# A change to a kernel

A Trainium2 kernel in raw Bass. Each change is traced through the code before it is run; then its result is given, and at the end why.

## The inputs

The reference program's inputs, by name, type and shape:

~~~text
x: float32 [6250, 256]
src: int32 [200000]
dst: int32 [200000]
L0_gnn_W: float32 [256, 256]
L0_gnn_att_src: float32 [4, 64]
L0_gnn_att_dst: float32 [4, 64]
L0_mix_W_qkv: float32 [256, 768]
L0_mix_b_qkv: float32 [768]
L0_mix_W_out: float32 [256, 256]
L0_mix_b_out: float32 [256]
L0_ffn_Wr: float32 [256, 8]
L0_ffn_br: float32 [8]
L0_ffn_W1: float32 [8, 256, 256]
L0_ffn_b1: float32 [8, 256]
L0_ffn_g1: float32 [8, 256]
L0_ffn_be1: float32 [8, 256]
L0_ffn_m1: float32 [8, 256]
L0_ffn_v1: float32 [8, 256]
L0_ffn_W2: float32 [8, 256, 256]
L0_ffn_b2: float32 [8, 256]
L0_ffn_g2: float32 [8, 256]
L0_ffn_be2: float32 [8, 256]
L0_ffn_m2: float32 [8, 256]
L0_ffn_v2: float32 [8, 256]
L0_ffn_Wo: float32 [8, 256, 256]
L0_ffn_bo: float32 [8, 256]
~~~

## The kernel

This version passes the check below. Parts that the changes do not touch are left out, as marked.

~~~python
from contextlib import ExitStack
import numpy as np
import concourse.bass as bass
from concourse import mybir
ALU = mybir.AluOpType
ACT = mybir.ActivationFunctionType
AX = mybir.AxisListType.X
F32 = mybir.dt.float32
BF16 = mybir.dt.bfloat16
I32 = mybir.dt.int32
P = 128
N, D = 6250, 256
HEADS, HD = 4, 64
NB = -(-N // P)
NPAD = NB * P
EDGES = 200000
CH = 4
GE = CH * P
# ... lines 19 to 22 left out
NVT = 448
TT = NVT * CH // P
LROWS = NVT + 1
NODST = 7000
BIG = 1.0e34
HC = HD + 1
RW = HEADS * HC
TW = RW + HEADS
E, LN_EPS, BN_EPS, DIV_EPS, NORM_EPS = 8, 1e-5, 1e-3, 1e-7, 1e-12
# ... lines 32 to 36 left out
ONE = 1
C_ID, C_IOTA, C_VALID, C_GLAST, C_THR, C_W = 0, P, 2 * P, 2 * P + NB, 2 * P + NB + 1, 2 * P + NB + 2
def bc(ap, axis, n):
    a = ap.unsqueeze(axis)
    shape = list(a.shape)
    shape[axis] = n
    return a.to_broadcast(shape)
def chain(eng, sem):
    n = [0]
    def link(ins):
        n[0] += 1
        ins.then_inc(sem, 1)
        eng.wait_ge(sem, ONE + n[0])
    return link
def settle(eng, sem):
    eng.sem_inc(sem, 1)
class Mem:
    sems = []
    def __init__(self, nc, ctx):
        self.nc, self.ctx, self.counts = nc, ctx, []
    def sb(self, name, shape, dt=F32):
        return self.ctx.enter_context(self.nc.sbuf_tensor(name, shape, dt))
    def ps(self, name, shape, dt=F32):
        return self.ctx.enter_context(self.nc.psum_tensor(name, shape, dt))
    def sem(self, name):
        Mem.sems.append(self.nc.alloc_semaphore(name=name))
        return Mem.sems[-1]
    def count(self, name):
        self.counts.append(self.sem(name))
        return self.counts[-1]
    def start_counts(self, ahead=()):
        with self.nc.Block() as block:
            @block.gpsimd
            def _(pool):
                for c in self.counts:
                    pool.sem_inc(c, ONE)
                for c, n in ahead:
                    pool.sem_inc(c, n)
    @staticmethod
    def clear(nc):
# ... lines 77 to 83 stand in the diff
        row = m.sb("row", [1, NVT])
        blkf = m.sb("blkf", [1, NVT])
        base = m.sb("base", [1, NVT])
        brk = m.sb("brk_row", [1, NVT])
        pack = m.sb("pack", [1, NVT // 4])
        ones = m.sb("ones_l", [P, P])
        below = m.sb("below", [P, NG])
        cnt = m.sb("cnt", [P, 3])
# ... lines 92 to 104 stand in the diff
            "firsts_f", "first_bc", "idx_ready", "pen_t", "rows_ready", "rows_bc", "base_ready"))
# ... lines 106 to 112 stand in the diff
                sp.dma_start(K.cst[:], io["cst"]).then_inc(consts_in, 16)
                sp.dma_start(row[:], io["cst_row"]).then_inc(consts_in, 16)
                sp.dma_start(first_i[:], io["firsts"]).then_inc(first_in, 16)
                for name in ("src", "dst"):
                    sp.dma_start(dr[name][0:NG, :], io[name][0:NG, :]).then_inc(copied, 16)
                    sp.dma_start(dr[name][NG + NX:LROWS, :], io[name][NG + NX:LROWS, :]).then_inc(copied, 16)
                sp.wait_ge(gathered, 32)
                for k, name in enumerate(("src", "dst")):
                    sp.dma_start(dr[name][NG:NG + NX, :], xrows[1:1 + NX, k, :]).then_inc(extra_in, 16)
# ... lines 122 to 132 stand in the diff
                for k, name in enumerate(("src", "dst")):
                    pool.indirect_dma_start(xrows[:, k, :], None, io[name],
                                            bass.IndirectOffsetOnAxis(ap=gidx[:, 0:1], axis=0)).then_inc(gathered, 16)
            @block.tensor
            def _(pe):
                pe.wait_ge(ones_set, ONE + 1)
                pe.wait_ge(firsts_f, ONE + 1)
                pe.matmul(ps_row[:, 0:NG], ones[0:1, :], base[0:1, 0:NG], start=True, stop=True).then_inc(first_bc, 1)
                pe.wait_ge(idx_ready, ONE + 1)
                pe.transpose(ps_pen[0:1, 0:P], cnt[:, 2:3], K.cst[:, C_ID:C_ID + P]).then_inc(pen_t, 1)
# ... lines 143 to 153 stand in the diff
                dve.memset(ones[:], 1.0).then_inc(ones_set, 1)
                link(dve.memset(blkf[:], 0.0))
                dve.wait_ge(first_in, 16)
                dve.tensor_copy(base[0:1, 0:NG], first_i[:]).then_inc(firsts_f, 1)
                link(dve.tensor_scalar(first_i[:], first_i[:], 7, None, ALU.arith_shift_right))
                link(dve.tensor_copy(blkf[0:1, 0:NG], first_i[:]))
                dve.wait_ge(consts_in, 32)
                link(dve.tensor_copy(blkf[0:1, NG:NG + NX], row[0:1, NG:NG + NX]))
                link(dve.tensor_copy(K.cstb[:], K.cst[:, 0:2 * P]))
                dve.wait_ge(first_bc, ONE + 1)
                link(dve.tensor_scalar(below[:], ps_row[:, 0:NG], K.cst[:, C_THR:C_THR + 1], None, ALU.is_lt))
# ... lines 165 to 173 left out
                link(dve.memset(brk[0:1, 0:NVT:SV], 0.0))
                link(dve.tensor_scalar(brk[:], brk[:], -1.0, BIG, ALU.add, ALU.mult))
                dve.engine_nop().then_inc(rows_ready, 1)
                b4 = blkf[:].rearrange("p (a b) -> p a b", b=4)
                pk = pack[:].unsqueeze(2)
                link(dve.scalar_tensor_tensor(pk, b4[:, :, 3:4], 64.0, b4[:, :, 2:3], ALU.mult, ALU.add))
                link(dve.scalar_tensor_tensor(pk, pk, 64.0, b4[:, :, 1:2], ALU.mult, ALU.add))
                link(dve.scalar_tensor_tensor(K.blk[:].unsqueeze(2), pk, 64.0, b4[:, :, 0:1], ALU.mult, ALU.add))
                dve.wait_ge(rows_bc, ONE + 2)
                dve.tensor_copy(base_bc[:], ps_base[:, 0:NVT]).then_inc(base_ready, 1)
# ... lines 184 to 238 stand in the diff
                act.activation(std[:], bnp[:, 8:10, :], ACT.Sqrt).then_inc(std_ready, 1)
            @block.tensor
            def _(pe):
                pe.wait_ge(w_in, 12 * 16)
                for ch in range(2):
                    for kh in range(2):
                        pe.transpose(ps[ch][:, kh * P:(kh + 1) * P],
                                     wqkv[:, kh, 2 * D + ch * P:2 * D + (ch + 1) * P],
                                     K.cst[:, C_ID:C_ID + P]).then_inc(turned, 1)
                pe.wait_ge(wvt_ready, ONE + 2)
                for mh in range(2):
                    for ch in range(2):
                        pe.matmul(ps[2][:, mh * D:(mh + 1) * D], wvt[:, ch, mh, :], wout[:, ch, :],
                                  start=(ch == 0), stop=(ch == 1)).then_inc(wvo, 1)
                pe.wait_ge(bvr_ready, ONE + 1)
                for ch in range(2):
                    pe.matmul(ps[3][:, 0:D], bvr[:, ch, :], wout[:, ch, :],
                              start=(ch == 0), stop=(ch == 1)).then_inc(bvw, 1)
            @block.vector
            def _(dve):
                link = chain(dve, dch)
                dve.wait_ge(w_in, 12 * 16)
                for kh in range(2):
                    for a in range(2):
                        link(dve.tensor_tensor(prod[:, a, :], K.wcat[:, kh, 0:D], att[:, a, :], ALU.mult))
                    for a in range(2):
                        link(dve.tensor_reduce(K.wcat[:, kh, D + 4 * a:D + 4 * a + 4],
                                               prod[:, a, :].rearrange("p (h c) -> p h c", c=HD), AX, ALU.add))
                for i in range(2):
                    link(dve.tensor_reduce(mean[:, 3 * i:3 * i + 2], wqkv[:, :, i * D:(i + 1) * D], AX, ALU.add))
                    link(dve.tensor_reduce(mean[:, 3 * i + 2:3 * i + 3], bqkv[:, i * D:(i + 1) * D], AX, ALU.add))
                link(dve.tensor_scalar(mean[:], mean[:], 1.0 / D, None, ALU.mult))
                for i, (w, b) in enumerate(((K.wq, K.bq), (K.wk, K.bk))):
                    for kh in range(2):
                        link(dve.tensor_scalar(w[:, kh, :], wqkv[:, kh, i * D:(i + 1) * D],
                                               mean[:, 3 * i + kh:3 * i + kh + 1], None, ALU.subtract))
                    link(dve.tensor_scalar(b[:], bqkv[:, i * D:(i + 1) * D],
                                           mean[:, 3 * i + 2:3 * i + 3], None, ALU.subtract))
                dve.tensor_copy(bvr[:], bc(bvc[:], 2, P)).then_inc(bvr_ready, 1)
                link(dve.tensor_scalar(bnp[:, 8:10, :], bnp[:, 8:10, :], BN_EPS, None, ALU.add))
# ... lines 279 to 281 left out
                link(dve.tensor_tensor(K.bns[:], bnp[:, 2:4, :], std[:], ALU.mult))
                link(dve.tensor_tensor(bnp[:, 0:2, :], bnp[:, 0:2, :], bnp[:, 6:8, :], ALU.subtract))
                link(dve.tensor_tensor(bnp[:, 0:2, :], bnp[:, 0:2, :], K.bns[:], ALU.mult))
                link(dve.tensor_tensor(K.bnb[:], bnp[:, 0:2, :], bnp[:, 4:6, :], ALU.add))
                dve.wait_ge(turned, ONE + 4)
                for ch in range(2):
                    dve.tensor_copy(wvt[:, ch, :, :], ps[ch][:, 0:D].rearrange("p (a b) -> p a b", b=P)).then_inc(wvt_ready, 1)
                dve.wait_ge(wvo, ONE + 4)
                link(dve.tensor_copy(K.wvo[:], ps[2][:].rearrange("p (a b) -> p a b", b=D)))
                dve.wait_ge(bvw, ONE + 2)
                link(dve.tensor_copy(K.bvw[:], ps[3][:, 0:D]))
                link(dve.tensor_tensor(K.cb[:], K.bvw[:], bout[:], ALU.add))
def project(nc, io, dr, K):
    with ExitStack() as ctx:
        m = Mem(nc, ctx)
# ... lines 297 to 310 left out
        att = m.sb("at_sb", [P, 2, D])
        ssb = m.sb("s_sb", [P, 8])
        ps_t = [m.ps(f"ps_xt{i}", [P, 512]) for i in range(2)]
        ps_p = [m.ps(f"ps_p{i}", [P, 512]) for i in range(2)]
        ps_k = [m.ps(f"ps_k{i}", [P, 512]) for i in range(2)]
        ps_a = m.ps("ps_a", [P, 512])
        ps_s = m.ps("ps_s", [P, 512])
        settled = m.count("settled_p")
        x_in, xnt_stored, rows_stored = ([m.sem(f"{n}{q}") for q in range(2)] for n in ("x_in", "xnt_stored", "rows_stored"))
        (set_, stats_d, aggr_d, var_d, std_d, rstd_d, xn_d, turned, xnt_d, proj_d, k_d, rows_d, kb_d, k2_d,
# ... lines 321 to 325 left out
        def pipeline(eng, front, back):
# ... lines 327 to 329 left out
            with eng.Fori(0, NI // 2) as i:
# ... lines 331 to 336 left out
        with nc.Block() as block:
            @block.sync
            def _(sp):
                def load(q, at):
                    sp.dma_start(x7[q][:], io["x"][bass.ds(at, IN_), :].rearrange("(j p) c -> p j c", p=P)).then_inc(x_in[q], 16)
                def store(q, i, f):
                    sp.wait_ge(xnt_d, ONE + i * (2 * IB) + (f + 1) * IB)
                    sp.dma_start(dr["xnt"][bass.ds(i * 2 + f, 1)].rearrange("o p c -> (o p) c"),
                                 xnt7[q][:].rearrange("p j k n -> p (j k n)")).then_inc(xnt_stored[q], 16)
                load(0, 0)
                load(1, IN_)
                store(0, 0, 0)
                with sp.Fori(0, (NI - 3) // 2) as i:
                    for q in range(2):
                        sp.wait_ge(xn_d, ONE + i * (2 * IB) + (q + 1) * IB)
                        load(q, i * (2 * IN_) + (q + 2) * IN_)
                        store(1 - q, i, q + 1)
                sp.wait_ge(xn_d, ONE + (NI - 2) * IB)
                load(0, (NI - 1) * IN_)
                store(1, 0, NI - 2)
                store(0, 0, NI - 1)
                for s in (xnt_stored, rows_stored):
                    for q in range(2):
                        sp.wait_ge(s[q], 16 + 16 * ((NI + 1 - q) // 2))
            @block.gpsimd
            def _(pool):
                pool.memset(k_acc[:], 0.0).then_inc(added, 1)
                pool.memset(kk_acc[:], 0.0).then_inc(added, 1)
                def back(q, t, u, ahead):
                    pool.wait_ge(kn_d, ONE + t(IB) + IB)
                    pool.wait_ge(added, ONE + t(2) + 2)
                    pool.tensor_tensor(k_acc[:], k_acc[:], k7[:], ALU.add).then_inc(added, 1)
                    pool.wait_ge(kk_d, ONE + t(IB) + IB)
                    pool.tensor_tensor(kk_acc[:], kk_acc[:], kk7[:], ALU.add).then_inc(added, 1)
                pipeline(pool, lambda q, t, u: None, back)
            @block.tensor
            def _(pe):
                pe.wait_ge(set_, ONE + 4)
                pe.matmul(ps_a[:, :], zeros[:, 0:P], zeros[:, :], start=True, stop=False, skip_group_check=True)
                def front(q, t, u):
                    for j in range(IB):
                        pe.wait_ge(xn_d, ONE + t(IB) + (j + 1))
                        pe.wait_ge(xnt_d, ONE + t(IB) + max(j - 1, 0))
                        for kh in range(2):
                            mm = pe.transpose(ps_t[j % 2][:, kh * P:(kh + 1) * P], xn7[q][:, j, kh * P:(kh + 1) * P],
                                              K.cst[:, C_ID:C_ID + P])
                        mm.then_inc(turned, 1)
                def back(q, t, u, ahead):
                    for j in range(IB):
# ... lines 386 to 392 left out
                        for kh in range(2):
                            mm = pe.matmul(ps_p[j % 2][:, 0:D + 2 * HEADS], xnt7[q][:, j, kh, :], K.wcat[:, kh, :],
# ... lines 395 to 402 left out
                    if ahead:
# ... lines 404 to 416 left out
            def _(act):
                def front(q, t, u):
                    act.wait_ge(var_d, ONE + t(1) + 1)
                    act.activation(var[:, 1, :], var[:, 0, :], ACT.Sqrt).then_inc(std_d, 1)
                def back(q, t, u, ahead):
                    for j in range(IB):
                        act.wait_ge(kb_d, ONE + t(IB) + (j + 1))
                        act.activation(k7[:, j, :], k7[:, j, :], ACT.Square, accum_out=ks7[:, 0, j:j + 1]).then_inc(k2_d, 1)
                        if j == 0:
                            act.wait_ge(rows_stored[q], u(16) + 16)
                            act.wait_ge(init_d, ONE + t(2))
                        act.wait_ge(proj_d, ONE + t(IB) + (j + 1))
                        act.copy(rows7[q][:, j, 0:RW].rearrange("p (h c) -> p h c", c=HC)[:, :, 0:HD],
                                 ps_p[j % 2][:, 0:D].rearrange("p (h c) -> p h c", c=HD))
                        act.copy(rows7[q][:, j, RW:RW + 2 * HEADS], ps_p[j % 2][:, D:D + 2 * HEADS]).then_inc(rows_d, 1)
                    act.wait_ge(rows_d, ONE + t(IB) + IB)
                    act.dma_start(dr["table"][bass.ds(t(IN_), IN_), :].rearrange("(j p) c -> p j c", p=P),
                                  rows7[q][:, :, 0:TW]).then_inc(rows_stored[q], 16)
                    act.wait_ge(added, ONE + t(2) + 2)
                    for j in range(IB):
                        act.wait_ge(kn_d, ONE + t(IB) + (j + 1))
                        act.activation(kk7[:, j, :], k7[:, j, :], ACT.Square).then_inc(kk_d, 1)
                        if j == 0 and ahead:
                            front(*ahead)
                pipeline(act, front, back)
                act.wait_ge(fin, ONE + 2)
                act.activation(ssb[:, 4:6], ssb[:, 2:4], ACT.Sqrt).then_inc(end_sq, 1)
            @block.vector
            def _(dve):
# ... lines 446 to 467 left out
                def turn(q, t, u):
                    dve.wait_ge(xnt_stored[q], u(16) + 16)
                    for j in range(IB):
                        dve.wait_ge(turned, ONE + t(IB) + (j + 1))
                        dve.tensor_copy(xnt7[q][:, j, :, :].rearrange("p k n -> p (k n)"), ps_t[j % 2][:, 0:2 * P]).then_inc(xnt_d, 1)
# ... lines 473 to 478 left out
                def back(q, t, u, ahead):
# ... lines 480 to 494 left out
                    dve.tensor_tensor(ks7[:, 1, :], ks7[:, 2, :], K.cst[:, bass.ds(t(IB) + C_VALID, IB)], ALU.mult).then_inc(r3_d, 1)
# ... lines 496 to 502 left out
                    at = bass.ds(t(IB), IB)
                    dve.tensor_copy(K.acc[:, at, :], rows7[q][:, :, 0:RW]).then_inc(init_d, 1)
                    dve.tensor_copy(K.state[:, at, :], rows7[q][:, :, RW:RW + 2 * HEADS]).then_inc(init_d, 1)
# ... lines 506 to 513 left out
                dve.tensor_copy(att[:], ps_a[:].rearrange("p (a b) -> p a b", b=D)).then_inc(fin, 1)
# ... lines 515 to 524 left out
def attend(nc, dr, K):
    with ExitStack() as ctx:
# ... lines 527 to 549 left out
        ps_t, ps_f, ps_m, ps_l = (m.ps(n, [P, 512]) for n in ("ps_at", "ps_f", "ps_m", "ps_l"))
        ps_o = [m.ps(f"ps_o{i}", [P, 2 * CH * P], BF16) for i in range(2)]
        ps_y = [m.ps(f"ps_y{i}", [P, 512]) for i in range(2)]
        got = [[m.sem(f"gathered{q}_{v}") for v in range(SV)] for q in range(2)]
        settled = m.count("settled_a")
        dl_in = [m.sem(f"dlist_in{q}") for q in range(2)]
# ... lines 556 to 577 left out
        with nc.Block() as block:
            @block.gpsimd
            def _(pool):
                for q in range(2):
                    pool.memset(idx[q][:], 0).then_inc(pool_i, 1)
                pool.wait_ge(pool_i, ONE + 2)
                def body(q, i, n):
                    pool.wait_ge(as_d, ONE + n(1))
                    pool.tensor_copy(idx[q][:], K.ix[:, bass.ds(n(SV * CH), SV * CH)]).then_inc(idx_d, 1)
                    pool.wait_ge(idx_d, ONE + n(1) + 1)
                    for v in range(SV):
                        pool.wait_ge(y_d, ONE + n(SV) + (v + 1))
                        pool.wait_ge(ya_d, ONE + n(SV) + (v + 1))
                        settle(pool, settled)
                        for j in range(CH):
                            c = v * CH + j
                            pool.indirect_dma_start(
                                xg[q][:, v, j, :], None, dr["table"],
                                bass.IndirectOffsetOnAxis(ap=idx[q][:, c:c + 1], axis=0)).then_inc(got[q][v], 16)
                steps(pool, body)
            @block.sync
            def _(sp):
                def body(q, i, n):
                    sp.wait_ge(dbig_d, ONE + n(1))
                    for h in range(HEADS):
                        sp.dma_start(dlist[q][h * SV:(h + 1) * SV, :],
                                     dr["dst"][bass.ds(n(SV), SV), :]).then_inc(dl_in[q], 16)
                steps(sp, body)
            @block.scalar
            def _(act):
                def body(q, i, n):
                    act.wait_ge(dl_in[q], i * (16 * HEADS) + 16 * HEADS)
                    act.wait_ge(step_d, ONE + n(2))
                    act.mul(dbig[:], dlist[q][:], BIG).then_inc(dbig_d, 1)
                    for v in range(SV):
                        act.wait_ge(got[q][v], i * (16 * CH) + 16 * CH)
                    act.wait_ge(at_d, ONE + n(CH))
                    act.copy(asrc[:], xg[q][:, :, :, RW:TW].rearrange("p v j h -> p j h v")).then_inc(as_d, 1)
                    act.wait_ge(look_d, ONE + n(1))
                    for p in range(SV // 2):
                        act.wait_ge(ho_d, ONE + n(SV // 2) + (p + 1))
                        act.copy(hot_t[:, 2 * p:2 * p + 2, :].rearrange("p v n -> p (v n)"), ps_o[p % 2][:]).then_inc(ht_d, 1)
                    for v in range(2):
                        widen(v, q, n)
                    act.wait_ge(fa_d, ONE + n(1) + 1)
                    act.wait_ge(acc_d, ONE + n(SV))
                    act.activation(fo[:], zz[:, 3, :], ACT.Exp).then_inc(fo_d, 1)
                    act.wait_ge(s4_d, ONE + n(1) + 1)
                    act.activation(w[:], sc[:].rearrange("p (c h) -> p c h", h=HEADS), ACT.Exp).then_inc(w_d, 1)
                    for v in range(SV):
                        if v >= 2:
                            widen(v, q, n)
                        act.wait_ge(w_d, ONE + n(1) + 1)
                        act.wait_ge(py_d, ONE + n(SV) + max(v - 1, 0))
                        for h in range(HEADS):
                            at = slice(h * HC, (h + 1) * HC)
                            mul = act.activation(y[v % 2][:, YV, at], xg[q][:, v, YV, at], ACT.Copy,
                                                 scale=w[:, v * CH + YV, h:h + 1])
                        mul.then_inc(ya_d, 1)
                def widen(v, q, n):
                    act.wait_ge(hot_d, ONE + n(4) + 4)
                    act.wait_ge(py_d, ONE + n(SV) + max(v - 1, 0))
                    act.copy(hotw[v % 2][:], hot[q][:, v, :, :]).then_inc(hotw_d, 1)
                steps(act, body)
            @block.tensor
            def _(pe):
                ident = K.cst[:, C_ID:C_ID + P]
                def body(q, i, n):
# ... lines 646 to 651 left out
                    for v in range(SV):
                        p = v // 2
                        pe.wait_ge(ht_d, ONE + n(SV // 2) + max(p - 1, 0))
                        for j in range(CH):
                            at = (v % 2 * CH + j) * P
# ... lines 657 to 694 left out
            def _(dve):
                dve.memset(st[:], 0.0).then_inc(gone_d, 1)
                dve.wait_ge(gone_d, ONE + 1)
                flat = HEADS * SV
                def build(part, q, at):
                    k = SV // 4
                    rel = K.rel[:, bass.ds(at + part * (k * CH), k * CH)]
                    dve.tensor_tensor(hot[q][:, part * k:(part + 1) * k, :, :].rearrange("p v j n -> p (v j) n"),
                                      bc(K.cstb[:, P:2 * P], 1, k * CH), bc(rel, 2, P), ALU.is_equal).then_inc(hot_d, 1)
                for part in range(4):
                    build(part, 0, 0)
                def body(q, i, n):
# ... lines 707 to 718 left out
                    dve.tensor_tensor_scan(fmax[:], step_[:], ps_t[0:flat, :], -BIG, ALU.add, ALU.max).then_inc(fmax_d, 1)
                    last = K.last[:, bass.ds(n(SV * CH), SV * CH)].rearrange("p (v j) -> p v j", j=CH)
# ... lines 721 to 724 left out
                    dve.tensor_tensor(parts[0].rearrange("p v j h -> p h v j"), kept, bc(last, 1, HEADS), ALU.mult).then_inc(tp1_d, 1)
                    dve.tensor_tensor(tails[:, 0].rearrange("p v j h -> p h v j"), kept, bc(last, 1, HEADS), ALU.mult).then_inc(tail_d, 1)
                    dve.tensor_copy(tail[:, :, :, 3 * HEADS], last).then_inc(tail_d, 1)
# ... lines 728 to 738 left out
                    for v in range(SV):
                        dve.tensor_copy(st[:, S1:S1 + 2 * flat].rearrange("p (s v) -> p s v", v=SV)[:, :, v:v + 1],
                                        K.state[:, bass.ds(blk[v], 1), :].rearrange("p o s -> p s o")).then_inc(loaded, 1)
                    dve.wait_ge(loaded, ONE + n(SV) + SV)
# ... lines 743 to 751 left out
                    dve.tensor_tensor(sv_[:].rearrange("p (h v) -> p h v", v=SV), hv(zz[:, 2, :], 0),
                                      bc(gone[:], 1, HEADS), ALU.add).then_inc(sv_d, 1)
                    dve.wait_ge(sv_d, ONE + n(1) + 1)
                    dve.tensor_tensor(sv_[:], sv_[:], st[:, S1:S1 + flat], ALU.max).then_inc(mx_d, 1)
                    dve.wait_ge(mx_d, ONE + n(1) + 1)
                    brk = K.brk[:, bass.ds(n(1), 1), :, :].rearrange("p o h v -> p (o h v)")
                    dve.tensor_tensor_scan(st[:, SN:SN + flat], brk, sv_[:], -BIG, ALU.add, ALU.max).then_inc(run_d, 1)
# ... lines 759 to 763 left out
                    dve.tensor_tensor(zz[:, 1, :], st[:, SN:SN + flat], st[:, S2:S2 + flat], ALU.add).then_inc(z1_d, 1)
                    dve.tensor_tensor(zz[:, 0, :], st[:, SN - 1:SN - 1 + flat], brk, ALU.add).then_inc(old1, 1)
# ... lines 766 to 768 left out
                    dve.tensor_tensor(zz[:, 0, :], zz[:, 0, :], st[:, S1:S1 + flat], ALU.max).then_inc(old_d, 1)
# ... lines 770 to 773 left out
                    dve.tensor_tensor(zz[:, 0, :], zz[:, 0, :], st[:, S2:S2 + flat], ALU.add).then_inc(z_d, 1)
# ... lines 775 to 798 left out
                    for v in range(SV + 1):
                        if v < SV:
                            dve.wait_ge(py_d, ONE + n(SV) + max(v - 1, 0))
                            dve.tensor_tensor(y[v % 2][:, 0:YV].rearrange("p j (h c) -> p j h c", c=HC),
                                              xg[q][:, v, 0:YV, 0:RW].rearrange("p j (h c) -> p j h c", c=HC),
                                              bc(w[:, v * CH:v * CH + YV, :], 3, HC), ALU.mult).then_inc(y_d, 1)
# ... lines 805 to 809 left out
                def split(k, src, n):
                    part = [pair[:, t, k * HEADS:(k + 1) * HEADS, :].rearrange("p h v -> p (h v)") for t in range(3)]
                    rest, done = pair_rest[:, k, :], 8 if k == 0 else 4
                    yield dve.tensor_copy(part[0], src).then_inc(pp_d, 1)
                    dve.wait_ge(pp_d, ONE + n(8) + (done - 3))
                    yield dve.tensor_tensor(rest, src, part[0], ALU.subtract).then_inc(pp_d, 1)
# ... lines 816 to 821 left out
                def scale(v, blk, n):
                    dve.wait_ge(acc_d, ONE + n(SV) + v)
                    dve.tensor_tensor(sums(blk), sums(blk), bc(hv(fo, 0)[:, :, v], 2, HC), ALU.mult).then_inc(sc_d, 1)
# ... lines 825 to 829 left out
def experts(nc, io, dr, K):
    with ExitStack() as ctx:
# ... lines 832 to 853 left out
        w_in = [m.sem(f"experts_in{e}") for e in range(E)]
        x_in, xnt_in, out_d = m.sem("x_in_e"), m.sem("xnt_in"), m.sem("out_stored")
# ... lines 856 to 859 left out
        S = {k: m.count("s_" + k) for k in names.split()}
# ... lines 861 to 875 left out
        with nc.Block() as block:
            @block.sync
            def _(sp):
                def node(k, q, t, before):
                    if k == 0:
                        if before:
                            sp.wait_ge(S["node_products"], ONE + t(NPR))
                        sp.dma_start(xnt7[:].rearrange("p j k n -> p (j k n)"),
                                     dr["xnt"][bass.ds(t(1), 1)].rearrange("o p c -> (o p) c")).then_inc(xnt_in, 16)
                        sp.dma_start(x7[:], io["x"][bass.ds(t(IN_), IN_), :].rearrange("(j p) c -> p j c", p=P)).then_inc(x_in, 16)
                        if not before:
                            for e in range(E):
                                for dst, name in ((w1, "w1"), (w2, "w2"), (wo, "wo")):
                                    sp.dma_start(dst[:, :, e, :], io[name][:, :, e, :]).then_inc(w_in[e], 16)
                def expert(e, q, t):
                    if e == E - 1:
                        sp.wait_ge(S["expert_added"], ONE + t(E * IB) + E * IB)
                        sp.dma_start(io["out"][bass.ds(t(IN_), IN_), :].rearrange("(j p) c -> p j c", p=P), yb[q][:]).then_inc(out_d, 16)
                        sp.wait_ge(out_d, t(16) + 16)
                        sp.sem_inc(S["stored"], 1)
                stages(sp, node, expert)
                sp.wait_ge(out_d, 16 * NI)
            @block.tensor
            def _(pe):
# ... lines 900 to 932 left out
                def expert(e, q, t):
                    if e == 0:
                        pe.wait_ge(S["node_reads"], ONE + t(NPR) + NPR)
                    pe.wait_ge(w_in[e], 48)
                    done = t(E * HB) + (e * HB)
                    for layer in range(2):
                        wl, src = ((w1, zt[q]), (w2, h1))[layer]
                        for half in range(2):
                            for mh in range(2):
# ... lines 942 to 945 left out
                                for kh in range(2):
                                    mm = pe.matmul(ps_h[g % 4][:, 0:HN], wl[:, kh, e, mh * P:(mh + 1) * P],
                                                   src[:, kh, half * HN:(half + 1) * HN], start=(kh == 0), stop=(kh == 1))
                                mm.then_inc(S["hidden_products"], 1)
                    for j in range(IB):
                        if j in (0, HN // P):
                            pe.wait_ge(S["hidden_done"], ONE + done + (4 + 6 + (2 if j else 0)))
                        pe.wait_ge(S["expert_added"], ONE + t(E * IB) + (e * IB + max(j - 1, 0)))
# ... lines 954 to 958 left out
            @block.scalar
            def _(act):
                def product(k, j, t):
                    act.wait_ge(S["node_products"], ONE + t(NPR) + (k * IB + j + 1))
                def node(k, q, t, before):
# ... lines 964 to 986 left out
                    elif k == 5:
                        for j in range(IB):
                            product(k, j, t)
                            act.copy(wt7[0:E, j, :], ps_n[(k * IB + j) % 2][0:E, 0:P]).then_inc(S["node_reads"], 1)
                def expert(e, q, t):
                    done = t(E * HB) + (e * HB)
# ... lines 993 to 1002 left out
            @block.vector
            def _(dve):
# ... lines 1005 to 1011 left out
                def node(k, q, t, before):
                    at = bass.ds(t(IB), IB)
# ... lines 1014 to 1027 left out
                    elif k == 2:
# ... lines 1029 to 1031 left out
                        step("den_done", t, dve.reciprocal(den[:].unsqueeze(3), K.acc[:, at, :].rearrange("p j (h c) -> p j h c", c=HC)[:, :, :, HD:HC]))
                        for j in range(IB):
                            product(k, j, t)
                            dve.tensor_tensor(yb[q][:, j, :], bank(k, j)[:, 0:D], x7[:, j, :], ALU.add).then_inc(S["node_reads"], 1)
                            a = K.acc[:, bass.ds(t(IB) + j, 1), :]
                            dve.tensor_tensor(q7[:, j, :].rearrange("p (h c) -> p h c", c=HD),
                                              a.rearrange("p o (h c) -> p (o h) c", c=HC)[:, :, 0:HD],
                                              bc(den[:, j, :], 2, HD), ALU.mult).then_inc(S["gat_done"], 1)
# ... lines 1040 to 1059 left out
                    elif k == 4:
                        for j in range(IB):
                            product(k, j, t)
                            dve.tensor_tensor(lg[:, j, :], bank(k, j)[:, 0:E], K.br[:], ALU.add).then_inc(S["node_reads"], 1)
                        dve.wait_ge(S["node_reads"], ONE + t(NPR) + (k + 1) * IB)
                        step("lg_max", t, dve.tensor_reduce(small[:, 3, :], lg[:], AX, ALU.max))
                        dve.tensor_tensor(lg[:], lg[:], bc(small[:, 3, :], 2, E), ALU.subtract).then_inc(S["lg_less"], 1)
# ... lines 1067 to 1069 left out
                        dve.tensor_tensor(wts[q][:], lg[:], bc(small[:, 6, :], 2, E), ALU.mult).then_inc(S["wts_done"], 1)
# ... lines 1071 to 1074 left out
                def expert(e, q, t):
                    if e == 0:
                        dve.wait_ge(S["node_reads"], ONE + t(NPR) + NPR)
                    dve.wait_ge(S["expert_added"], ONE + t(E * IB) + e * IB)
                    for j in range(IB):
                        dve.wait_ge(S["expert_products"], ONE + t(E * IB) + (e * IB + j + 1))
# ... lines 1081 to 1083 left out
def graph_layer(nc, io):
    with ExitStack() as ctx:
        m = Mem(nc, ctx)
        Mem.sems = []
        dr = {"src": nc.dram_tensor("list_src", [LROWS, GE], I32).ap(),
              "dst": nc.dram_tensor("list_dst", [LROWS, GE], I32).ap(),
              "table": nc.dram_tensor("edge_table", [NPAD, TW], F32).ap(),
              "xnt": nc.dram_tensor("xn_turned", [NI, P, IB * D], F32).ap()}
        class K:
            cst = m.sb("cst", [P, C_W])
            cstb = m.sb("cstb", [P, 2 * P], BF16)
            acc = m.sb("acc", [P, NB, RW])
            state = m.sb("state", [P, NB, 2 * HEADS])
            wq, wvo, kvw = (m.sb(n, [P, 2, D]) for n in ("wq", "wvo", "kvw"))
            bq, cb = (m.sb(n, [P, D]) for n in ("bq", "cb"))
            bns, bnb = (m.sb(n, [P, 2, 2 * E]) for n in ("bns", "bnb"))
            wr, br, bo = m.sb("wr", [P, 2, E]), m.sb("br", [P, E]), m.sb("bo", [E, D])
        with ExitStack() as lists:
            ml = Mem(nc, lists)
            K.rel = ml.sb("rel", [P, NVT * CH], BF16)
            K.last = ml.sb("last", [P, NVT * CH], BF16)
# ... lines 1105 to 1116 stand in the diff
        experts(nc, io, dr, K)
def kernel(**inputs):
    import concourse.bacc as bacc
    from concourse.bass_utils import run_bass_kernel_spmd as run
    a = {k: np.asarray(v) for k, v in inputs.items()}
    def rows(w):
        return np.ascontiguousarray(w.reshape(2, P, -1).transpose(1, 0, 2))
    def expert_rows(w):
        return np.ascontiguousarray(w.reshape(E, 2, P, D).transpose(2, 1, 0, 3))
    def channels(v):
        return v.reshape(E, 2, P).transpose(2, 0, 1).reshape(P, 2 * E)
# ... lines 1128 to 1133 left out
    cst = np.zeros((P, C_W), np.float32)
    cst[:, C_ID:C_ID + P] = np.eye(P)
    cst[:, C_IOTA:C_IOTA + P] = np.arange(P)
    cst[:, C_VALID:C_VALID + NB] = np.arange(NB) * P + np.arange(P)[:, None] < N
    cst[:, C_GLAST] = np.arange(P) % CH == CH - 1
    cst[:, C_THR] = np.arange(P) * P
# ... lines 1140 to 1142 left out
    given = {
        "x": x, "src": edges(a["src"], 0), "dst": edges(a["dst"], NODST), "cst": cst, "cst_row": cst_row,
        "firsts": np.ascontiguousarray(a["dst"][::GE].reshape(1, NG)),
        "w_gat": rows(a["L0_gnn_W"]), "att_src": a["L0_gnn_att_src"].reshape(D), "att_dst": a["L0_gnn_att_dst"].reshape(D),
        "w_qkv": rows(a["L0_mix_W_qkv"]), "b_qkv": a["L0_mix_b_qkv"],
        "bv_col": np.ascontiguousarray(a["L0_mix_b_qkv"][2 * D:].reshape(2, P).T),
        "w_out": rows(a["L0_mix_W_out"]), "b_out": a["L0_mix_b_out"],
        "w_r": rows(a["L0_ffn_Wr"]), "b_r": a["L0_ffn_br"], "b_o": a["L0_ffn_bo"],
        "w1": expert_rows(a["L0_ffn_W1"]), "w2": expert_rows(a["L0_ffn_W2"]), "wo": expert_rows(a["L0_ffn_Wo"]),
        "bn": np.stack([channels(f[n + i]) for n in ("b", "g", "be", "m", "v") for i in "12"], axis=1),
    }
    nc = bacc.Bacc("TRN2", target_bir_lowering=False, num_devices=1)
    io = {k: nc.dram_tensor(f"in_{k}", v.shape, mybir.dt.from_np(v.dtype), kind="ExternalInput").ap()
          for k, v in given.items()}
    io["out"] = nc.dram_tensor("out_x", (NPAD, D), F32, kind="ExternalOutput").ap()
    graph_layer(nc, io)
    r = run(nc, [{f"in_{k}": v for k, v in given.items()}], core_ids=[0])
    return r.results[0]["out_x"][:N]
~~~

## The check

Each version is built for the chip and then run in the instruction-level simulator with its race detector on. The run must end, and the outputs must be finite and agree with the reference within bounds. A version can fail by a data race, a semaphore race, a deadlock, NaN or inf, wrong values, a read of memory that it has not written, or a refusal by the build. The simulator fills memory that was never written with NaN and refuses most reads of bytes that still belong to an earlier tile.

## Change 1, to the kernel above

~~~diff
--- before.py
+++ after.py
@@ -77,7 +77,25 @@
         nc.clear_and_free_semaphores(Mem.sems)
         nc.all_engine_barrier()
         Mem.sems = []
-def edge_lists(nc, io, dr, K):
+class Given:
+    def __init__(self, m, io, K):
+        self.wqkv = m.sb("wqkv", [P, 2, 3 * D])
+        self.bqkv = m.sb("bqkv", [P, 3 * D])
+        self.wout = m.sb("wout", [P, 2, D])
+        self.bout = m.sb("bout", [P, D])
+        self.bvc = m.sb("bvc", [P, 2])
+        self.att = m.sb("att", [P, 2, D])
+        self.bnp = m.sb("bnp", [P, 10, 2 * E])
+        self.loaded = m.sem("w_in")
+        self.loads = ((self.wqkv[:], io["w_qkv"]), (self.wout[:], io["w_out"]), (self.bvc[:], io["bv_col"]),
+                      (self.bqkv[:], io["b_qkv"].partition_broadcast(P)),
+                      (self.bout[:], io["b_out"].partition_broadcast(P)),
+                      (self.att[:, 0, :], io["att_src"].partition_broadcast(P)),
+                      (self.att[:, 1, :], io["att_dst"].partition_broadcast(P)),
+                      (K.wcat[:, :, 0:D], io["w_gat"]), (self.bnp[:], io["bn"]),
+                      (K.wr[:], io["w_r"]), (K.br[:], io["b_r"].partition_broadcast(P)),
+                      (K.bo[0:E, :], io["b_o"]))
+def edge_lists(nc, io, dr, K, W):
     with ExitStack() as ctx:
         m = Mem(nc, ctx)
         first_i = m.sb("first_i", [1, NG], I32)
@@ -92,13 +110,13 @@
         gidx = m.sb("gidx", [P, 1], I32)
         xrows = m.sb("xrows", [P, 2, GE], I32)
         base_bc = m.sb("base_bc", [P, NVT])
-        raw = m.sb("raw", [P, 3, P], I32)
-        rawf = m.sb("rawf", [P, 3, P])
+        raw = m.sb("raw", [P, 3, TT, P], I32)
+        rawf = [m.sb(f"rawf{q}", [P, 3, P]) for q in range(2)]
         ps_row = m.ps("ps_row", [P, 512])
         ps_pen = m.ps("ps_pen", [P, 512])
         ps_base = m.ps("ps_base", [P, 512])
         ps_brk = m.ps("ps_brk", [P, 512])
-        ps_t = [m.ps(f"ps_t{i}", [P, 512]) for i in range(3)]
+        ps_t = [m.ps(f"ps_t{i}", [P, 512]) for i in range(2)]
         consts_in, first_in, copied, gathered, extra_in = map(m.sem, (
             "consts_in", "first_in", "lists_copied", "extra_gathered", "extra_stored"))
         firsts_f, first_bc, idx_ready, pen_t, rows_ready, rows_bc, base_ready = map(m.count, (
@@ -106,7 +124,7 @@
         tile_in = m.sem("tile_in")
         dch, ones_set, cast, turned, spread = map(m.count, (
             "dve_chain_l", "ones_set_l", "tile_cast", "tile_turned", "tile_spread"))
-        m.start_counts()
+        m.start_counts(((spread, 3),))
         with nc.Block() as block:
             @block.sync
             def _(sp):
@@ -122,11 +140,13 @@
                 sp.wait_ge(copied, 64)
                 sp.wait_ge(extra_in, 32)
                 flat = {k: dr[k].rearrange("g e -> (g e)") for k in ("src", "dst")}
-                with sp.Fori(0, TT) as t:
-                    sp.wait_ge(spread, ONE + t * 3)
-                    for k, (name, ahead) in enumerate((("dst", 0), ("dst", 1), ("src", 0))):
-                        sp.dma_start(raw[:, k, :], flat[name][bass.ds(t * (P * P) + ahead, P * P)]
-                                     .rearrange("(p e) -> p e", e=P)).then_inc(tile_in, 16)
+                for k, (name, ahead) in enumerate((("dst", 0), ("dst", 1), ("src", 0))):
+                    sp.dma_start(raw[:, k, :, :], flat[name][ahead:ahead + TT * P * P]
+                                 .rearrange("(t p e) -> p t e", p=P, e=P)).then_inc(tile_in, 16)
+            @block.scalar
+            def _(act):
+                for dst, src in W.loads:
+                    act.dma_start(dst, src).then_inc(W.loaded, 16)
             @block.gpsimd
             def _(pool):
                 pool.wait_ge(idx_ready, ONE + 1)
@@ -143,11 +163,13 @@
                 pe.wait_ge(rows_ready, ONE + 1)
                 pe.matmul(ps_base[:, 0:NVT], ones[0:1, :], base[0:1, :], start=True, stop=True).then_inc(rows_bc, 1)
                 pe.matmul(ps_brk[:, 0:NVT], ones[0:1, :], brk[0:1, :], start=True, stop=True).then_inc(rows_bc, 1)
-                with pe.Fori(0, TT) as t:
-                    pe.wait_ge(spread, ONE + t * 3)
-                    pe.wait_ge(cast, ONE + t * 4 + 4)
-                    for k in range(3):
-                        pe.transpose(ps_t[k][:, 0:P], rawf[:, k, :], K.cst[:, C_ID:C_ID + P]).then_inc(turned, 1)
+                with pe.Fori(0, TT // 2) as i:
+                    for q in range(2):
+                        pe.wait_ge(cast, ONE + i * 8 + (4 * q + 4))
+                        pe.wait_ge(spread, ONE + i * 6 + 3 * q)
+                        for k in range(3):
+                            pe.transpose(ps_t[q][:, k * P:(k + 1) * P], rawf[q][:, k, :],
+                                         K.cst[:, C_ID:C_ID + P]).then_inc(turned, 1)
             @block.vector
             def _(dve):
                 link = chain(dve, dch)
@@ -184,55 +206,46 @@
                 dve.tensor_copy(K.brk[:], bc(ps_brk[:, 0:NVT].rearrange("p (s v) -> p s v", v=SV), 2, HEADS))\
                    .then_inc(base_ready, 1)
                 dve.wait_ge(base_ready, ONE + 2)
-                with dve.Fori(0, TT) as t:
-                    dve.wait_ge(tile_in, t * 48 + 48)
-                    dve.wait_ge(turned, ONE + t * 3)
-                    dve.tensor_copy(rawf[:, 0, :], raw[:, 0, :]).then_inc(cast, 1)
-                    dve.tensor_copy(rawf[:, 1, :], raw[:, 2, :]).then_inc(cast, 1)
-                    dve.tensor_tensor(rawf[:, 2, :], raw[:, 0, :], raw[:, 1, :], ALU.not_equal).then_inc(cast, 1)
-                    dve.wait_ge(cast, ONE + t * 4 + 3)
-                    dve.tensor_tensor(rawf[:, 2, P - 1:P], rawf[:, 2, P - 1:P], K.cst[:, C_GLAST:C_GLAST + 1],
+                dve.wait_ge(tile_in, 48)
+                def casts(q, i, k):
+                    tile = [raw[:, c, bass.ds(i * 2 + k, 1), :].rearrange("p o e -> p (o e)") for c in range(3)]
+                    dve.tensor_tensor(rawf[q][:, 2, :], tile[0], tile[1], ALU.not_equal).then_inc(cast, 1)
+                    dve.tensor_copy(rawf[q][:, 0, :], tile[0]).then_inc(cast, 1)
+                    dve.tensor_copy(rawf[q][:, 1, :], tile[2]).then_inc(cast, 1)
+                    dve.wait_ge(cast, ONE + i * 8 + (4 * k + 1))
+                    dve.tensor_tensor(rawf[q][:, 2, P - 1:P], rawf[q][:, 2, P - 1:P], K.cst[:, C_GLAST:C_GLAST + 1],
                                       ALU.max).then_inc(cast, 1)
-                    dve.wait_ge(turned, ONE + t * 3 + 3)
-                    at = bass.ds(t * P, P)
+                def spreads(q, i):
+                    dve.wait_ge(turned, ONE + i * 6 + (3 * q + 3))
+                    at = bass.ds(i * (2 * P) + q * P, P)
                     dve.tensor_tensor(K.rel[:, at].rearrange("p (v j) -> p v j", j=CH),
-                                      ps_t[0][:, 0:P].rearrange("p (v j) -> p v j", j=CH),
-                                      bc(base_bc[:, bass.ds(t * (P // CH), P // CH)], 2, CH),
+                                      ps_t[q][:, 0:P].rearrange("p (v j) -> p v j", j=CH),
+                                      bc(base_bc[:, bass.ds(i * (2 * P // CH) + q * (P // CH), P // CH)], 2, CH),
                                       ALU.subtract).then_inc(spread, 1)
-                    dve.tensor_copy(K.ix[:, at], ps_t[1][:, 0:P]).then_inc(spread, 1)
-                    dve.tensor_copy(K.last[:, at], ps_t[2][:, 0:P]).then_inc(spread, 1)
-def weights(nc, io, K):
+                    dve.tensor_copy(K.ix[:, at], ps_t[q][:, P:2 * P]).then_inc(spread, 1)
+                    dve.tensor_copy(K.last[:, at], ps_t[q][:, 2 * P:3 * P]).then_inc(spread, 1)
+                casts(0, 0, 0)
+                with dve.Fori(0, TT // 2 - 1) as i:
+                    for q in range(2):
+                        casts(1 - q, i, q + 1)
+                        spreads(q, i)
+                casts(1, TT // 2 - 1, 1)
+                spreads(0, TT // 2 - 1)
+                spreads(1, TT // 2 - 1)
+def weights(nc, K, W):
     with ExitStack() as ctx:
         m = Mem(nc, ctx)
-        wqkv = m.sb("wqkv", [P, 2, 3 * D])
-        bqkv = m.sb("bqkv", [P, 3 * D])
-        wout = m.sb("wout", [P, 2, D])
-        bout = m.sb("bout", [P, D])
-        bvc = m.sb("bvc", [P, 2])
+        wqkv, bqkv, wout, bout, bvc, att, bnp, w_in = W.wqkv, W.bqkv, W.wout, W.bout, W.bvc, W.att, W.bnp, W.loaded
         bvr = m.sb("bvr", [P, 2, P])
-        att = m.sb("att", [P, 2, D])
         prod = m.sb("prod", [P, 2, D])
         mean = m.sb("mean_w", [P, 6])
-        bnp = m.sb("bnp", [P, 10, 2 * E])
         std = m.sb("bn_std", [P, 2, 2 * E])
         wvt = m.sb("wvt", [P, 2, 2, P])
         ps = [m.ps(f"ps_w{i}", [P, 512]) for i in range(4)]
-        w_in = m.sem("w_in")
         dch, turned, wvt_ready, wvo, bvw, bvr_ready, var_ready, std_ready = map(m.count, (
             "dve_chain_w", "wv_turned", "wvt_ready", "wvo_done", "bvw_done", "bvr_ready", "bn_var", "bn_std"))
         m.start_counts()
         with nc.Block() as block:
-            @block.sync
-            def _(sp):
-                for dst, src in ((wqkv[:], io["w_qkv"]), (wout[:], io["w_out"]), (bvc[:], io["bv_col"]),
-                                 (bqkv[:], io["b_qkv"].partition_broadcast(P)),
-                                 (bout[:], io["b_out"].partition_broadcast(P)),
-                                 (att[:, 0, :], io["att_src"].partition_broadcast(P)),
-                                 (att[:, 1, :], io["att_dst"].partition_broadcast(P)),
-                                 (K.wcat[:, :, 0:D], io["w_gat"]), (bnp[:], io["bn"]),
-                                 (K.wr[:], io["w_r"]), (K.br[:], io["b_r"].partition_broadcast(P)),
-                                 (K.bo[0:E, :], io["b_o"])):
-                    sp.dma_start(dst, src).then_inc(w_in, 16)
             @block.scalar
             def _(act):
                 act.wait_ge(var_ready, ONE + 1)
@@ -1105,12 +1118,14 @@
             K.ix = ml.sb("ix", [P, NVT * CH], I32)
             K.brk = ml.sb("brk", [P, NVT // SV, HEADS, SV], BF16)
             K.blk = ml.sb("blk", [1, NVT // 4], I32)
-            edge_lists(nc, io, dr, K)
             with ExitStack() as early:
                 me = Mem(nc, early)
                 K.wcat = me.sb("wcat", [P, 2, D + 2 * HEADS])
                 K.wk, K.bk, K.bvw = me.sb("wk", [P, 2, D]), me.sb("bk", [P, D]), me.sb("bvw", [P, D])
-                weights(nc, io, K)
+                with ExitStack() as given:
+                    W = Given(Mem(nc, given), io, K)
+                    edge_lists(nc, io, dr, K, W)
+                    weights(nc, K, W)
                 project(nc, io, dr, K)
             Mem.clear(nc)
             attend(nc, dr, K)
~~~

### Trace

1. The hunks in order.
- `Given` is a new class. It allocates `wqkv, bqkv, wout, bout, bvc, att, bnp`, the semaphore `w_in` (as `W.loaded`), and a list of twelve loads.
- `raw` grows to `[P, 3, TT, P]`, `rawf` becomes two buffers, and `ps_t` goes from three banks to two.
- `spread` starts three higher.
- The sync loop of loads becomes three large DMAs, and a new scalar block issues the weight loads.
- The tensor loop takes two tiles a trip, with three transposes packed in one `ps_t[q]`.
- The vector loop is split into `casts` and `spreads`, software-pipelined.
- `weights` loses its allocations and its sync block.
- `graph_layer` opens `early` and `given` before `edge_lists`.

2. Sizes of the loads. `TT = 448*4/128 = 14`. Each DMA reads 14*16384 = 229376 elements from offset 0 or 1, so the last index is 229376. The list holds 449*512 = 229888 elements, so it is in bounds. The printed copies write rows `0:NG`, `NG:NG+NX` and `NG+NX:LROWS`, which is every row. `sp.wait_ge(copied, 64)` covers the four copies and `extra_in, 32` the two stores, both ahead of the loads. The view `"(t p e) -> p t e"` has shape [128, 14, 128], matching `raw[:, k, :, :]`. Partitions stay in dim 0 on the SBUF side, and offset 1 is aligned to 4 bytes.

3. Does one wait cover `raw`? The three DMAs add 48 to `tile_in`, and vector has `dve.wait_ge(tile_in, 48)` before the first `casts`. The Trainium skill's DMA page says a shared semaphore misleads for intermediate values. Here 48 is the full total, so all bytes have landed. Nothing rewrites `raw`, so dropping the sync wait on `spread` uncovers nothing.

4. Tile numbers in vector. `casts(0,0,0)` handles tile 0 in buffer 0. Trip i=0, q=0: `casts(1,0,1)` is tile 1, buffer 1, then `spreads(0,0)` is tile 0. q=1: `casts(0,0,2)` is tile 2, buffer 0, then `spreads(1,0)` is tile 1. Middle trip i=3: casts 7 and 8, spreads 6 and 7. Last trip i=5: casts 11 and 12, spreads 10 and 11. The tail is `casts(1,6,1)` for tile 13 and spreads for 12 and 13. Every tile 0..13 is cast once and spread once, with buffer parity equal to tile parity.

5. Is `rawf[q]` overwritten while the tensor engine reads it? Casts of tile 2 write `rawf[0]`, last read by the transposes of tile 0. `spreads(0,0)` comes first and waits `turned >= ONE+3`. In general, casts of t+1 follow spreads of t-1, which waits `ONE+3t`, all transposes through t-1. At the tail, casts of 13 follow the wait for tile 11, value ONE+36. The overwrite is ordered.

6. Inside `casts` the fourth instruction updates column 127 of `rawf[q][:, 2, :]` in place. The skill's VectorE page warns that a same-engine read after write needs a semaphore. The wait is `cast >= ONE + i*8 + 4*k + 1`. For tile 0 this is ONE+1, for tile 2 (i=0, k=2) ONE+9, for tile 13 (i=6, k=1) ONE+53. Four increments a tile make 4t+1 the first increment of tile t, and `not_equal` has been moved to first. Could one of the two copies supply that increment instead? They come later in the same strict FIFO queue, and all increments of `cast` come from vector, so the prefix is `not_equal`. The copies write slots 0 and 1, away from slot 2.

7. Tensor waits `cast >= ONE + i*8 + 4*q + 4`, that is ONE+4(t+1): ONE+4 for tile 0, ONE+56 for tile 13. Total increments are 14*4 = 56, so the last is reachable and includes the in-place maximum.

8. PSUM reuse. `start_counts(((spread, 3),))` makes the start ONE+3. Tensor waits `ONE + i*6 + 3*q` = ONE+3t. Tiles 0 and 1 go at once, into separate unused banks. Tile 2 needs ONE+6, which is the start plus the three reads of tile 0, before it overwrites `ps_t[0]`. Tile 13 needs ONE+39 = ONE+3+36, reads of tiles 0..11. Without the head start tile 2 would demand tile 1 as well; with it the distance is exactly two. The increments of `pool` happen in the earlier block.

9. Can vector read a bank that tensor writes? Tile t is read from `ps_t[t%2]` after `turned >= ONE+3(t+1)`; tensor may by then write only tile t+1, in the other bank. Three transposes share a bank at columns 0:128, 128:256, 256:384. The PSUM page says cleared bits leave data intact, and none of these accumulates, so packing harms nothing. Reads use `P:2*P` for `ix` (slot 1, source) and `2*P:3*P` for `last` (slot 2), matching the casts. Banks in use are 4+2 = 6 of 8.

10. Cycle question: casts of t+1 stand before spreads of t. Casts wait only for their own first increment; tensor tile t needs casts of t and spreads of t-2, both earlier in vector order. No cycle. `K.rel` columns are `i*256+q*128` and `base_bc` columns `i*64+q*32`; for tile 13 these end at 1792 and 448, the tensor ends.

11. Weight loads. `W.loads` has twelve entries, each adding 16, and `weights` waits `w_in, 12 * 16` in tensor and vector before use. The scalar engine reads `bnp` only after `var_ready`; its vector producer follows the same wait. `K.wcat` is allocated before `Given` is built. The destinations stay allocated through both functions, and scratch from `edge_lists` does not overlap them while `given` is open. `w_in` is not among the counted semaphores, so it begins at 0; `Mem.clear` comes after `project`. The printed parts of `weights` use no `io`.

12. Space. Persistent tensors are about 64 KB, lists 18 KB, early 6 KB, given 15 KB, and `edge_lists` about 42 KB with `raw` at 21504 bytes. That is roughly 145 KB of about 208 KiB. The scopes close in reverse order, so `project` sees its former space.

13. New operands: integer `raw` slices on vector with one dynamic tile index, flattened along the free dimension, both inputs starting at partition 0. The loads issued from scalar are plain copies of equal dtype, which HWDGE allows.

14. The riskiest new access is the shortened wait before the in-place `ALU.max`, closed by `not_equal` being first and by `(4 * k + 1)`. Next is the two-bank reuse, closed by the head start of 3. Remaining doubt lies in builder behaviour for the dynamic slices. The forecast is a pass.

Verdict before the run: it passes the check (chance of passing: 90 in 100).

### Result

The version passed the check.

## Why change 1 passed

A near version failed with a data race:

~~~text
PsumBankConflict: PSUM bank conflict (core 0): DVE READ(ps_t0) and the earlier PE WRITE(ps_t0) both use PSUM bank 4, partitions 0-31, and nothing orders them: the earlier instruction is PE instruction #8 and engine DVE is only synchronized with PE instructions through #7.
Prior Instruction I-152 :  PE Matmult wait:S[tile_spread]>=R[PE_tmp_149] out=[dt.float32@ps_t0_set+128:[[512, 128], [1, 128]]] in=[dt.float32@cst_set:[[307, 128], [1, 128]], dt.float32@rawf1_set:[[384, 128], [1, 128]]] start_tensor_calc=True stop_tensor_calc=True is_transpose=True tile_size=(128, 128) tile_position=(0, 0)  update:S[tile_turned]++1
[cut]
~~~

From that version to this one:

~~~diff
--- before.py
+++ after.py
@@ -117,5 +117,5 @@
         ps_base = m.ps("ps_base", [P, 512])
         ps_brk = m.ps("ps_brk", [P, 512])
-        ps_t = [m.ps(f"ps_t{i}", [P, 512]) for i in range(3)]
+        ps_t = [m.ps(f"ps_t{i}", [P, 512]) for i in range(2)]
         consts_in, first_in, copied, gathered, extra_in = map(m.sem, (
             "consts_in", "first_in", "lists_copied", "extra_gathered", "extra_stored"))
@@ -169,5 +169,5 @@
                         pe.wait_ge(spread, ONE + i * 6 + 3 * q)
                         for k in range(3):
-                            pe.transpose(ps_t[k][:, q * P:(q + 1) * P], rawf[q][:, k, :],
+                            pe.transpose(ps_t[q][:, k * P:(k + 1) * P], rawf[q][:, k, :],
                                          K.cst[:, C_ID:C_ID + P]).then_inc(turned, 1)
             @block.vector
@@ -219,11 +219,10 @@
                     dve.wait_ge(turned, ONE + i * 6 + (3 * q + 3))
                     at = bass.ds(i * (2 * P) + q * P, P)
-                    here = slice(q * P, (q + 1) * P)
                     dve.tensor_tensor(K.rel[:, at].rearrange("p (v j) -> p v j", j=CH),
-                                      ps_t[0][:, here].rearrange("p (v j) -> p v j", j=CH),
+                                      ps_t[q][:, 0:P].rearrange("p (v j) -> p v j", j=CH),
                                       bc(base_bc[:, bass.ds(i * (2 * P // CH) + q * (P // CH), P // CH)], 2, CH),
                                       ALU.subtract).then_inc(spread, 1)
-                    dve.tensor_copy(K.ix[:, at], ps_t[1][:, here]).then_inc(spread, 1)
-                    dve.tensor_copy(K.last[:, at], ps_t[2][:, here]).then_inc(spread, 1)
+                    dve.tensor_copy(K.ix[:, at], ps_t[q][:, P:2 * P]).then_inc(spread, 1)
+                    dve.tensor_copy(K.last[:, at], ps_t[q][:, 2 * P:3 * P]).then_inc(spread, 1)
                 casts(0, 0, 0)
                 with dve.Fori(0, TT // 2 - 1) as i:
~~~

The easiest place to break is PSUM. Tensor now runs one tile ahead: `m.start_counts(((spread, 3),))` with `pe.wait_ge(spread, ONE + i * 6 + 3 * q)` lets it transpose tile t+1 while vector still reads tile t. Only tile t+2 waits for the reads of tile t.

That is sound because the bank follows the tile's parity: `ps_t[q][:, k * P:(k + 1) * P]` is written, and `ps_t[q]` is read. Tile t+1 goes to the other bank. Tile 2, the first to reuse `ps_t[0]`, waits for ONE+6, which is the start ONE+3 plus the three reads of tile 0.

The near version had the same waits but chose the bank by `k` and the columns by `q`. Its message names a PE write to `ps_t0` at offset 128 from `rawf1`, so `q` = 1, `k` = 0. The DVE read's columns are cut; it is likely tile 0's `ps_t[0][:, here]`. The columns were disjoint and the bank was the same. The rule is in the message ("both use PSUM bank 4, partitions 0-31, and nothing orders them") and in the Trainium skill's page "PSUM — Partial Sum Buffer": two engines may not touch one bank and quadrant together, even at disjoint columns.

On a chip the near version risks `PSUM_COLLISION` and wrong data; not run. This version on a chip: not run.

The trace in hindsight. The forecast was right. Steps 8 and 9 decided it: tensor waits for ONE+3t against a start of ONE+3, so it can only be writing tile t+1, in the other bank, while vector reads tile t. Recounted, tile 2 needs ONE+6, tile 13 needs ONE+39, the final `cast` is ONE+56, and six banks are in use. Step 14 ranked the in-place `ALU.max` above bank reuse; the near run shows what bank reuse costs when the index is wrong. In step 11, that `var_ready` follows the `w_in` wait rests on left-out lines. The pass settles step 14's doubt about the dynamic slices for the build and simulator.

To carry over. When a pipelining change lets the tensor engine run one tile ahead of the vector reader, check that the PSUM bank, and not merely the column range, changes with the tile's parity, and that the wait before bank reuse counts the reads of two tiles back.
